# A change to a kernel

A Trainium2 kernel in raw Bass. Each change is traced through the code before it is run; then its result is given, and at the end why.

## The inputs

From the reference program:

~~~python
kernel_name = 'mk_sandwich_d1_jaxref_r4_83e46d'
_drawn_inputs = setup_inputs
def setup_inputs(seed: int=0):
    np.random.seed(seed)
    _w = jnp.asarray
    def _L0_attn_setup():
        import jax, jax.numpy as jnp
        import numpy as np
        D_MODEL = 256
        NUM_HEADS = 16
        HEAD_DIM = D_MODEL // NUM_HEADS
        key = jax.random.key(seed)
        ks = jax.random.split(key, 5)
        B, S = (1, 1024)
        scale = 0.02
        return {'x': jax.random.normal(ks[0], (B, S, D_MODEL), dtype=jnp.float32), 'w_q': jax.random.normal(ks[1], (D_MODEL, D_MODEL), dtype=jnp.float32) * scale, 'w_k': jax.random.normal(ks[2], (D_MODEL, D_MODEL), dtype=jnp.float32) * scale, 'w_v': jax.random.normal(ks[3], (D_MODEL, D_MODEL), dtype=jnp.float32) * scale, 'w_o': jax.random.normal(ks[4], (D_MODEL, D_MODEL), dtype=jnp.float32) * scale}
    _L0_attn_in = _L0_attn_setup()
    def _L0_ffn_setup():
        import jax, jax.numpy as jnp
        import numpy as np
        DIM = 256
        def _reference_tuple_inner(x, W_r, W_k, W_v, mu_r, mu_k):
            B, T, C = x.shape
            x_prev = jnp.concatenate([jnp.zeros((B, 1, C), x.dtype), x[:, :-1, :]], axis=1)
            xr = mu_r * x + (1.0 - mu_r) * x_prev
            xk = mu_k * x + (1.0 - mu_k) * x_prev
            r = jax.nn.sigmoid(jnp.einsum('btc,dc->btd', xr, W_r))
            k = jnp.einsum('btc,dc->btd', xk, W_k)
            k_act = jnp.square(jax.nn.relu(k))
            out = r * jnp.einsum('btc,dc->btd', k_act, W_v)
            new_state = x[:, -1, :]
            return (out, new_state)
        key = jax.random.key(seed)
        ks = jax.random.split(key, 6)
        B, T, C = (8, 512, DIM)
        x = jax.random.normal(ks[0], (B, T, C), dtype=jnp.float32)
        s = 1.0 / np.sqrt(C)
        W_r = jax.random.uniform(ks[1], (C, C), jnp.float32, -s, s)
        W_k = jax.random.uniform(ks[2], (C, C), jnp.float32, -s, s)
        W_v = jax.random.uniform(ks[3], (C, C), jnp.float32, -s, s)
        mu_r = jax.random.uniform(ks[4], (C,), jnp.float32)
        mu_k = jax.random.uniform(ks[5], (C,), jnp.float32)
        return {'x': x, 'W_r': W_r, 'W_k': W_k, 'W_v': W_v, 'mu_r': mu_r, 'mu_k': mu_k}
    _L0_ffn_in = _L0_ffn_setup()
    _d = {'L0_attn_x': _L0_attn_in['x'], 'L0_attn_w_q': _L0_attn_in['w_q'], 'L0_attn_w_k': _L0_attn_in['w_k'], 'L0_attn_w_v': _L0_attn_in['w_v'], 'L0_attn_w_o': _L0_attn_in['w_o'], 'L0_ffn_W_r': _L0_ffn_in['W_r'], 'L0_ffn_W_k': _L0_ffn_in['W_k'], 'L0_ffn_W_v': _L0_ffn_in['W_v'], 'L0_ffn_mu_r': _L0_ffn_in['mu_r'], 'L0_ffn_mu_k': _L0_ffn_in['mu_k']}
    _x0 = _d['L0_attn_x']
    _d['L0_attn_x'] = jax.random.normal(jax.random.fold_in(jax.random.key(seed), 1), (8, 1024, 256), dtype=_x0.dtype)
    del _x0
    return _d
def setup_inputs(seed=0):
    import zlib
    import numpy as np
    out = dict(_drawn_inputs(seed))
    spreads = {}
    factors = {}
    for name, (base, spread) in spreads.items():
        noise = np.random.default_rng([zlib.crc32(name.encode()), seed]).standard_normal(out[name].shape)
        drawn = base * np.exp(spread * noise) if base else spread * noise
        out[name] = jnp.asarray(drawn.astype(out[name].dtype))
    for name, factor in factors.items():
        out[name] = (out[name] * factor).astype(out[name].dtype)
    return out
~~~

## The kernel

This version passes the check below. Parts that the changes do not touch are left out, as marked.

~~~python
from contextlib import ExitStack
import collections
import itertools
import concourse.bass as bass
import numpy as np
from concourse import mybir
F32 = mybir.dt.float32
F32R = mybir.dt.float32r
BF16 = mybir.dt.bfloat16
I32 = mybir.dt.int32
ALU = mybir.AluOpType
ACT = mybir.ActivationFunctionType
AX = mybir.AxisListType
B, S, D, H = 8, 1024, 256, 16
# ... lines 15 to 18 left out
REST = "rest"
# ... lines 20 to 23 left out
class Engine:
    def __init__(self, sem):
        self.sem, self.n, self.queue = sem, 0, []
    def op(self, fn, *waits):
        self.n += 1
        self.queue.append((fn, waits, self.sem, 1))
        return (self.sem, self.n)
    def last(self):
        return (self.sem, self.n)
    def quiet(self, fn, *waits):
        self.queue.append((fn, waits, None, 0))
    def dma(self, fn, counter, *waits):
        counter[1] += 16
        self.queue.append((fn, waits, counter[0], 16))
        return (counter[0], counter[1])
def sandwich_kernel(nc, x, wpack, consts, out):
    with ExitStack() as ctx:
        def sb(name, shape, dt=F32):
            return ctx.enter_context(nc.sbuf_tensor(name, shape, dt))
        def sem(name):
            return ctx.enter_context(nc.semaphore(name))
        WH = sb("WH", [128, 7, 2, 256], F32R)
        WL = sb("WL", [128, 7, 2, 256], F32R)
        ident = sb("ident", [128, 128])
# ... lines 48 to 50 left out
        half = sb("half", [128, 8])
        xA = sb("xA", [128, 8, 256])
        xB = [sb(f"xB{i}", [128, 4, 256]) for i in range(2)]
        xnT = [sb(f"xnT{i}", [128, 2, 1024], F32R) for i in range(2)]
        A = sb("A", [128, 1024])
        Bf = [sb(f"B{i}", [128, 1024], F32R) for i in range(2)]
        C = [sb(f"C{i}", [128, 1024], F32R) for i in range(2)]
        Z = sb("Z", [128, 2, 516])
        CC = sb("CC", [128, 2, 16, 32])
        On = sb("On", [128, 512])
        T = [sb(f"T{i}", [128, 512]) for i in range(2)]
# ... lines 62 to 68 left out
        V = [sb(f"V{i}", [128, 8, 16, 17]) for i in range(2)]
# ... lines 70 to 83 left out
        PO = ctx.enter_context(nc.psum_tensor("O", [128, 512], F32))
        PM = [ctx.enter_context(nc.psum_tensor(f"M{i}", [128, 512], F32)) for i in range(3)]
        pe, act, dve, pool = (Engine(sem(f"s_{n}")) for n in ("pe", "act", "dve", "pool"))
        sp = Engine(None)
        s_const = [sem("s_const"), 0]
        s_w = [[sem(f"s_w{i}"), 0] for i in range(4)]
        s_xa = [[sem(f"s_xa{i}"), 0] for i in range(2)]
# ... lines 91 to 97 stand in the diff
        stored, scr_read = {}, {}
        g_pe, g_dve, g_sp = sem("g_pe"), sem("g_dve"), sem("g_sp")
        state = {"xA_read": None, "qk_read": None, "ln1": {}}
        x_here = {}
        def load_xa(b):
            for g in range(2):
                x_here[b, g] = sp.dma(lambda e, g=g: e.dma_start(
                    xA[:, 4 * g:4 * g + 4, :], x[b, g * 512:g * 512 + 512, :].rearrange("(t p) c -> p t c", p=128)),
                    s_xa[g], state["xA_read"])
# ... lines 107 to 114 left out
        wide = CC[:, :, :, :].rearrange("p m y r -> p (m y r)")
        wide_here = act.dma(lambda e: e.dma_start(wide, wpack[:, 3588:4612]), s_wide)
        load_weights(act, A, "wq", "wk")
        sp.dma(lambda e: e.dma_start(ident[:, :], consts[:, 0:128]), s_const)
# ... lines 119 to 121 left out
        half_set = pool.op(lambda e: e.memset(half[:, :], -0.5))
        lines = [pool.op(lambda e, i=i: e.memset(PT[i][0:2, :, :], 1.0 - i)) for i in range(2)]
        load_weights(sp, xb_flat[0], "wv", "wo")
        load_weights(sp, xb_flat[1], "wkf", "wvf")
        load_weights(sp, T[0], "wr")
        for qd, i, a in itertools.product(range(4), range(2), range(2)):
            rows_all = sp.dma(lambda e, a=a, i=i, dst=(KS, QS)[i][qd]: e.dma_start(
# ... lines 129 to 135 left out
        for i in range(2):
            v_ones = dve.op(lambda e, i=i: e.memset(V[i][:, :, :, 16:17], 1.0))
        tk = {"acc_free": dve.op(lambda e: e.memset(PO[:, :], 1.0))}
# ... lines 139 to 157 stand in the diff
                    resting.append(work)
                    return
        freed = itertools.count()
        freed_as = [-1, -1, -1]
        def free_bank(k, d):
            bank_free[k] = [d]
            freed_at[k], freed_as[k] = step_now[0], next(freed)
        def choose(age):
            behind = set()
            banks = [k for k in range(3) if bank_free[k] is not None and step_now[0] >= freed_at[k] + age]
            banks.sort(key=lambda k: freed_as[k])
# ... lines 169 to 174 stand in the diff
                    for k in block.bank:
                        bank_free[k] = None
                    return block
                behind.add(block.chain)
            return None
        def queue(ops, *waits):
# ... lines 181 to 210 stand in the diff
                if not able:
                    return
                a = min(able, key=lambda a: took[a])
                cost, fn, waits = tile[a].pop(0)
                took[a] += cost
                if tile[a]:
                    pe.quiet(fn, *waits)
                else:
                    ends[a] = pe.op(fn, *waits)
        def step_part(age):
            fresh = not (tile[0] or tile[1])
            if fresh and not begin(age):
                return
            ends = [None, None]
            limit = [sum(op[0] for op in tile[a]) / 2 - .03 if fresh else 1e9 for a in range(2)]
            emit(*limit, ends)
            if ends[0] is not None:
                now[0].token = ends[0]
            if ends[1] is not None:
                block = now[1]
                now[1] = None
                until_rest(block.done(block.bank[0], PM[block.bank[0]], ends[1]))
        doubled = [False]
        def pump(left, age=1):
# ... lines 235 to 247 stand in the diff
                    until_rest(work)
        def rows_of(a):
            return slice(64 * a, 64 * a + 64)
        def feature_half(name, mt, moving):
            n = W_NAMES.index(name)
            def half(m, a):
                rows, out = rows_of(a), []
                for k, (c, (i, j)) in enumerate(itertools.product(range(2), TERMS)):
                    w = (WH, WL)[i][rows, n, c, mt * 128:mt * 128 + 128]
                    out.append((.216, lambda e, k=k, w=w, v=moving(j, c, rows): e.matmul(
                        m[:, :], w, v, start=(a == 0 and k == 0), stop=(a == 1 and k == 5))))
                return out
            return half
        def token_half(name, still):
            n = W_NAMES.index(name)
            def half(m, a):
                rows, out = rows_of(a), []
                for k, (t, c, (i, j)) in enumerate(itertools.product(range(2), range(2), TERMS)):
                    w = (WH, WL)[j][rows, n, c, :]
                    out.append((.117, lambda e, k=k, t=t, w=w, v=still(i, c, t, rows): e.matmul(
# ... lines 268 to 279 stand in the diff
        def borrow():
            k = lent[0] % 3
            lent[0] += 1
# ... lines 283 to 287 left out
        def copy(dst, src, *waits):
            if copier[0] == "act":
                return act.op(lambda e: e.activation(dst, src, ACT.Copy), *waits)
            return dve.op(lambda e: e.tensor_copy(dst, src), *waits)
# ... lines 292 to 297 left out
        xnt_ready = {}
        ln1_r = {}
        def ln1_stats(b, g):
            ts = range(4 * g, 4 * g + 4)
            toks = [dve.op(lambda e, t=t: e.bn_stats(st[:, t, :], xA[:, t, :]), x_here[b, g]) for t in ts]
            for t, k in zip(ts, toks):
                d = dve.op(lambda e, t=t: e.bn_aggr(mv[:, t, :], st[:, t, :]), k)
            cols = slice(4 * g, 4 * g + 4)
            p = pool.op(lambda e, cols=cols: e.tensor_scalar(ve[:, cols], mv[:, cols, 1], EPS, None, ALU.add),
                        d)
            ln1_r[g] = pool.op(lambda e, cols=cols: e.tensor_tensor(rs1[:, cols], ve[:, cols], half[:, cols],
                                                                    ALU.pow), p, half_set)
        def ln1_norm(b, g):
            for t in range(4 * g, 4 * g + 4):
# ... lines 312 to 334 stand in the diff
                return None if None in found else found
            return ready
        def p_qk(b, i, mt, n):
            cols = slice(n * 512, n * 512 + 512)
            def done(k, m, p):
                state["qk_read"] = p
                u = i if b else next(sent) % 3
                hi, lo = parts[u]
                h = copy(hi.bitcast(F32R), m[:, :], p, *part_read[u])
                d = dve.op(lambda e: e.tensor_tensor(lo.bitcast(F32R), m[:, :], hi, ALU.subtract), h)
                free_bank(k, d)
                for j in range(2):
                    dst = scr[i, 8 * mt:8 * mt + 8, i ^ j ^ 1, :, cols]
                    tok = sp.dma(lambda e, j=j, dst=dst: e.dma_start(dst, parts[u][j]), s_scr[u],
                                 (h, d)[j], *scr_read.get(mt, []))
# ... lines 350 to 356 stand in the diff
            def done(k, m, p):
                d = copy(
                    V[b % 2][:, 2 * g:2 * g + 2, :, 0:16],
# ... lines 360 to 367 stand in the diff
                state["qk_read"] = tk["B_read"] = tok
                for a in range(2):
                    rows = slice(64 * a, 64 * a + SHIFT)
                    h = act.op(lambda e, rows=rows: e.activation(dst[rows, p, cols], m[rows, :], ACT.Copy), tok)
                for a in range(2):
                    rows = slice(64 * a + 32 * i, 64 * a + 32 * i + 16)
                    d = dve.op(lambda e, rows=rows: e.tensor_tensor(dst[rows, p, cols], m[rows, :],
                                                                    dst[rows, p, cols].bitcast(F32), ALU.subtract), h)
                free_bank(k, d)
                here.setdefault((0, 0, i, n), []).append(d)
                if meanwhile:
                    meanwhile.pop(0)()
            def half(m, a):
                rows, out = rows_of(a), []
                for k, (c, (j, l)) in enumerate(itertools.product(range(2), TERMS)):
                    still = Bf[j][rows, 512 * i + 256 * c + 128 * p:512 * i + 256 * c + 128 * p + 128]
# ... lines 384 to 390 stand in the diff
            cols = slice(512 * halves[0], 512 * halves[-1] + 512)
            for i in tensors:
                dst, runs = ((QS, Q_RUNS), (KS, K_RUNS))[i]
                waits = [stored[b, qd // 2, i, n] for n in halves] + [quad_done.get((b - 1, qd)), rows_all]
                for a, (slot, j, n) in itertools.product(range(2), runs):
                    tok = sp.dma(lambda e, i=i, dst=dst, a=a, slot=slot, j=j, n=n: e.dma_start(
                        dst[qd][64 * a + 16 * slot:64 * a + 16 * (slot + n), :, cols].bitcast(F32),
                        scr[i, 4 * qd + a:4 * qd + 4:2, j:j + n, :, cols].rearrange("h j r n -> (j r) h n")),
                        counter, *waits)
            for i, n in itertools.product(tensors, halves):
                here[b, qd, i, n] = [tok]
            scr_read[qd // 2] = (scr_read.get(qd // 2, []) + [tok])[-2:]
# ... lines 403 to 406 left out
        def maxima(b, qd, hf):
# ... lines 408 to 410 left out
            all_here = here[b, qd, 0, hf] + here[b, qd, 1, 0] + here[b, qd, 1, 1]
            def on_pe(e):
                for w_ in exps + all_here + [rows_all]:
                    e.wait_ge(w_[0], w_[1])
                for u in range(16):
# ... lines 416 to 419 left out
                    for kh in range(2):
                        ins = e.matmul(PS[u % 2][:, kh, :], QS[qd][rows, p, qt * 128:qt * 128 + 128],
                                       KS[qd][rows, p, kh * 512:kh * 512 + 512], start=True, stop=True)
                    ins.then_inc(g_pe, 1)
                e.wait_ge(g_dve, 19 * n + 16)
                e.transpose(PS[0][0:16, 0, 0:128], mx[:, 0:16], ident[:, :]).then_inc(g_pe, 1)
# ... lines 426 to 456 left out
        def scores(i):
            b, qd, hf, kt = steps[i]
            if kt == 0:
                maxima(b, qd, hf)
            for p in range(2):
                waits = [rows_all, *here[b, qd, 0, hf], *here[b, qd, 1, kt // 4]]
                if (i - 1, p) in exp_of:
                    waits.append(exp_of[i - 1, p])
                for a in range(2):
                    rows = slice(64 * a, 64 * a + ROWS)
                    fn = lambda e, p=p, a=a, rows=rows: e.matmul(
                        PS[p][:, a, :], KS[qd][rows, p, kt * 128:kt * 128 + 128],
                        QS[qd][rows, p, hf * 512:hf * 512 + 512], start=True, stop=True)
                    if a == 0:
                        pe.quiet(fn, *waits)
# ... lines 472 to 477 left out
        def values(i):
            b, qd, hf, kt = steps[i]
            g = i // 8
            waits = [exp_of[i, 0], exp_of[i, 1], v_ready[b, kt // 2]]
            if kt == 0:
                waits.append(tk["acc_free"])
            for j in range(4):
                fn = lambda e, j=j: e.matmul(PO[32 * j:32 * j + 17, :], V[b % 2][:, kt, 4 * qd + j, :],
                                             PT[i % 2][:, j, :], start=(kt == 0), stop=(kt == 7))
                if j < 3:
                    pe.quiet(fn, *waits)
                    waits = []
# ... lines 490 to 495 left out
        def quad(g, qd):
            at, half = T[g % 2], qd % 2
# ... lines 498 to 511 left out
            cols = slice(512 * (qd // 2), 512 * (qd // 2) + 512)
# ... lines 513 to 517 left out
            tk["T", g % 2] = tk["cT", g // 4, qd // 2] = d
# ... lines 519 to 525 left out
        At = A[:, :].rearrange("p (t c) -> p t c", t=4)
        def have(*keys, more=()):
            def ready():
                found = [tk.get(key) for key in keys]
                return None if None in found else (*found, *(split_of[name] for name in more))
            return ready
        def norm_stats(g, src, *ready):
            toks = [dve.op(lambda e, t=t: e.bn_stats(sth[:, 2 * g + t, :], src(t)), *ready) for t in range(2)]
# ... lines 534 to 537 left out
            r = pool.op(lambda e: e.tensor_tensor(rsh[:, ts], veh[:, ts], half[:, 0:2], ALU.pow), p)
            return r, d
        def normed(n, dst, src, *waits):
            return dve.op(lambda e: e.tensor_scalar(dst, src, mvh[:, n, 0:1], rsh[:, n:n + 1],
                                                    ALU.subtract, ALU.mult), *waits)
        def o_y(u, g):
            hf = u % 2
            def done(k, m, p):
                tk["cT_read"] = p
                r, d0 = norm_stats(g, lambda t: m[:, t * 256:t * 256 + 256], p)
                yield REST
                for t in range(2):
                    d = normed(2 * g + t, At[:, 2 * g + t, :], m[:, t * 256:t * 256 + 256], r, d0,
                               tk.get("A_free"))
                free_bank(k, d)
                ts = slice(2 * g, 2 * g + 2)
                q = dve.op(lambda e: e.tensor_tensor(xB[hf][:, ts, :], xB[hf][:, ts, :], At[:, ts, :], ALU.add),
                           d, xb_ready[u])
                r, d0 = norm_stats(g, lambda t: xB[hf][:, 2 * g + t, :], q)
                yield REST
                for t in range(2):
                    n = 2 * g + t
                    d = normed(n, At[:, n, :], xB[hf][:, n, :], r, d0)
                tk["xn2", u, g] = d
# ... lines 562 to 569 stand in the diff
                    d0 = dve.op(lambda e: e.memset(Z[:, c, 0:1], 0.0), tk.get("Z_read"))
                else:
# ... lines 572 to 584 stand in the diff
                z, zp = Z[:, c, 1:513], Z[:, c, 0:512]
                cols = slice(c * 512, c * 512 + 512)
                k1, diff, f1 = borrow()
                d = dve.op(lambda e: e.tensor_tensor(diff[:, :], z, zp, ALU.subtract), *tk["z", c], *f1)
                k = dve.op(lambda e: e.scalar_tensor_tensor(
                    out=A[:, cols], in0=diff[:, :], scalar=mu[:, 2 + c:3 + c], in1=zp,
                    op0=ALU.mult, op1=ALU.add), d, tk["A_read"], c_here)
                d = copy(C[0][:, cols], A[:, cols], k, tk.get("C_read"))
                tk["xk", u, c] = side().op(lambda e: e.tensor_tensor(
                    C[1][:, cols], A[:, cols], C[0][:, cols].bitcast(F32), ALU.subtract), d)
                lent_to.append((k1, diff, k))
            def for_r(c, k1, diff, k):
                cols = slice(c * 512, c * 512 + 512)
# ... lines 598 to 601 left out
                d = copy(Bf[0][:, cols], diff[:, :], k, tk.get("B_read"))
                d = dve.op(lambda e: e.tensor_tensor(Bf[1][:, cols], diff[:, :], Bf[0][:, cols].bitcast(F32),
                                                     ALU.subtract), d)
                scratch_free[k1] = [d]
                tk["xr", u, c] = d
            for c in range(2):
                yield REST
                for_k(c)
            for c in range(2):
                yield REST
                for_r(c, *lent_to[c])
        def o_k(u, mt):
            def done(k, m, p):
                k1, r, f1 = borrow()
                d = dve.op(lambda e: e.tensor_scalar(r[:, :], m[:, :], 0.0, None, ALU.max), p, *f1)
                free_bank(k, d)
                tk["sq", mt] = k1, r, side().op(lambda e: e.tensor_tensor(r[:, :], r[:, :], r[:, :], ALU.mult), d)
                if not mt:
                    return
                yield REST
                for t in range(2):
                    part(t, p)
            def part(t, p):
                k1, r, q = tk["sq", t]
                cols = slice(t * 512, t * 512 + 512)
                d = copy(C[0][:, cols], r[:, :], q, p)
                d = dve.op(lambda e: e.tensor_tensor(C[1][:, cols], r[:, :], C[0][:, cols].bitcast(F32),
                                                     ALU.subtract), d)
                scratch_free[k1] = [d]
                tk["kact", u, t] = d
# ... lines 632 to 637 left out
        def o_r(u, g):
            def done(k, m, p):
                tk["B_read"] = p
                sg = sig_of(u, g)
                z_free = [tk["mixed", 0], tk["mixed", 1], tk["carry", 0], tk["carry", 1]]
                if u == 2 * B - 1:
                    z_free = [pv_of[len(steps) - 1]]
                d = act.op(lambda e: e.activation(sg, m[:, :], ACT.Tanh, scale=0.5), p, *z_free)
                free_bank(k, d)
                tk["sig", u, g] = d
            def still(i, c, t, rows):
                return Bf[i][rows, c * 512 + (2 * g + t) * 128:c * 512 + (2 * g + t) * 128 + 128]
            return Block("behind", token_half("wr", still), have(("xr", u, 0), ("xr", u, 1), more=("wr",)), done)
        def o_v(u, g):
            b, hf = u // 2, u % 2
            def done(k, m, p):
                tk["C_read"] = p
                cols = slice(g * 512, g * 512 + 512)
                d = dve.op(lambda e: e.scalar_tensor_tensor(
                    out=A[:, cols], in0=sig_of(u, g), scalar=1.0, in1=m[:, :], op0=ALU.add, op1=ALU.mult), p,
                    tk["sig", u, g], tk["xk", u, 0], tk["xk", u, 1])
                free_bank(k, d)
                tk["Z_read"] = d
                r, d0 = norm_stats(g, lambda t: At[:, 2 * g + t, :], d)
                yield REST
                for t in range(2):
                    n = 2 * g + t
                    d = normed(n, At[:, n, :], At[:, n, :], r, d0)
                ts = slice(2 * g, 2 * g + 2)
                q = side().op(lambda e: e.tensor_tensor(xB[hf][:, ts, :], xB[hf][:, ts, :], At[:, ts, :], ALU.add),
                              d)
                tk["A_free"] = q
                if u == 2 * B - 1:
# ... lines 671 to 676 left out
                        xB[hf][:, :, :]), s_out[hf], tk["added", hf], q)
                tk["added", hf] = q
            def still(i, c, t, rows):
# ... lines 680 to 692 stand in the diff
                if b == 1:
                    return
                b, word = b - 1, "V"
            if word[0] in "TQKVDE":
                if b == B:
                    return
                waiting.append(p_turn(b, *at) if word[0] == "T" else p_v(b, *at) if word[0] == "V" else
                               p_direct("DE".index(word[0]), *at) if word[0] in "DE" else
                               p_qk(b, "QK".index(word[0]), *at))
                if waiting[-1].ready() is not None:
                    waiting[-1].seen = step_now[0] - 1
            elif u >= 0:
                waiting.append({"y": o_y, "z": o_z, "k": o_k, "r": o_r, "v": o_v}[word[0]](u, *at))
        def split_weights(names):
            for name in names:
                n = W_NAMES.index(name)
                src, here = stage[name]
                hi = WH[:, n, :, :].rearrange("p a b -> p (a b)")
                lo = WL[:, n, :, :].rearrange("p a b -> p (a b)")
                if name == "wvf":
                    d = dve.op(lambda e, src=src: e.tensor_scalar(src, src, 0.5, None, ALU.mult), here)
                    d = copy(hi, src, d)
                else:
                    d = copy(hi, src, here)
                split_of[name] = dve.op(lambda e, lo=lo, src=src, hi=hi: e.tensor_tensor(lo, src, hi.bitcast(F32),
                                                                                      ALU.subtract), d)
        def run(words):
            for word in words.split():
                block(0, 0, word)
            run_all()
# ... lines 723 to 725 left out
        for n, m in ((0, m0), (1, m1)):
            for t in range(2):
                for k in range(2):
                    wt = stage[("wq", "wk")[n]][0][:, k * 256 + t * 128:k * 256 + t * 128 + 128]
                    fn = lambda e, m=m, t=t, k=k, wt=wt: e.matmul(m[:, t * 128:t * 128 + 128], wt, wt,
                                                                  start=(k == 0), stop=(k == 1))
                    grams = pe.op(fn, stage["wq"][1])
        keep_warm(2)
        ln1_stats(0, 0)
        ln1_norm(0, 0)
        for i in range(2):
            cols = slice(512 * i, 512 * i + 512)
# ... lines 738 to 744 stand in the diff
        gram = temp[:, 0:256]
        for t in range(2):
            d = dve.op(lambda e, t=t: e.tensor_tensor(gram[:, t * 128:t * 128 + 128],
# ... lines 748 to 758 left out
        def sum_all():
            p = pe.op(lambda e: e.matmul(m1[0:1, 0:2], ones[:, :], gsm[:, 2:4], start=True, stop=True),
                      *flagging, half_set)
            d = dve.op(lambda e: e.tensor_reduce(gsm[0:1, 4:5], m1[0:1, 0:2], AX.X, ALU.add), p)
# ... lines 763 to 774 stand in the diff
            if u == 0:
                for word in FIRST.split():
                    block(0, -1, word)
            for word in (EVEN, ODD)[hf].split():
                block(b + 1, u - 1, word)
            for s in range(32):
                i = step_now[0] = 32 * u + s
                if i + 1 < len(steps):
                    scores(i + 1)
# ... lines 784 to 790 stand in the diff
                    until_rest(work)
                resting[:0] = rested[go:]
                if u == 0 and 7 <= s < 11:
# ... lines 794 to 800 stand in the diff
                    load_xa(b + 2)
                if hf == 1 and s in LN1_AT and b + 2 < B:
                    k = LN1_AT.index(s)
                    (ln1_stats, ln1_norm)[k % 2](b + 2, k // 2)
                if b + 1 < B and hf == 1 and s in SPREAD_AT:
                    spread(b + 1, SPREAD_AT.index(s))
# ... lines 807 to 813 stand in the diff
        def play(e, eng):
            reg = None
            waited = {}
            for fn, waits, sm, by in eng.queue:
                if isinstance(waits, str):
                    if reg is None:
                        e.wait_ge(flagged[0], flagged[1])
                        reg = e.value_load(flag[0:1, 0:1], min_val=0, max_val=1)
                    with e.If(reg):
                        fn(e)
                    continue
                need = {}
                for wt in waits:
                    if wt is not None:
                        key = wt[0].name
                        if need.get(key, (None, 0))[1] < wt[1]:
                            need[key] = wt
                for key, wt in need.items():
# ... lines 832 to 834 left out
                ins = fn(e)
                if sm is not None:
# ... lines 837 to 856 left out
def kernel(**inputs):
# ... lines 858 to 861 left out
    def rows(a, order=_np.arange(256)):
# ... lines 863 to 870 left out
    wide = [w.reshape(128, 2, 256)[:, :, heads].reshape(128, 512) for w in packed[0:2]]
# ... lines 872 to 882 left out
~~~

## The check

Each version is built for the chip and then run in the instruction-level simulator with its race detector on. The run must end, and the outputs must be finite and agree with the reference within bounds. A version can fail by a data race, a semaphore race, a deadlock, NaN or inf, wrong values, a read of memory that it has not written, or a refusal by the build. The simulator fills memory that was never written with NaN and refuses most reads of bytes that still belong to an earlier tile.

## Change 1, to the kernel above

~~~diff
--- before.py
+++ after.py
@@ -91,7 +91,7 @@
         s_xb = [[sem(f"s_xb{i}"), 0] for i in range(2)]
         s_out = [[sem(f"s_out{i}"), 0] for i in range(2)]
         s_qk = [[sem(f"s_qk{i}"), 0] for i in range(4)]
-        s_first = [[sem(f"s_first{i}"), 0] for i in range(4)]
+        s_first = [[sem(f"s_first{i}"), 0] for i in range(10)]
         s_rows, s_wide = [sem("s_rows"), 0], [sem("s_wide"), 0]
         s_scr = [[sem(f"s_scr{i}"), 0] for i in range(3)]
         scr = nc.dram_tensor("scr", [2, 16, 2, 16, 1024], F32, kind="Internal").ap()
@@ -139,19 +139,18 @@
         bank_free, freed_at = [[], [], []], [-9, -9, -9]
         waiting = []
         tile, took, now = [[], []], [0.0, 0.0], [None, None]
-        turning = [None]
         step_now = [-9]
         resting = []
         class Block:
             cost, banks = 2, 1
-            def __init__(self, chain, half, ready, done, queued=()):
+            def __init__(self, chain, half, ready, done, queued=(), tokens=None):
                 self.chain, self.half, self.ready, self.done = chain, half, ready, done
-                self.seen, self.queued = None, queued
+                self.seen, self.queued, self.tokens = None, queued, tokens
         class Turn:
-            cost, banks = 2, 2
-            def __init__(self, chain, halves, ready, done):
-                self.chain, self.halves, self.ready, self.done = chain, halves, ready, done
-                self.seen, self.queued = None, ()
+            cost, banks = 1, 1
+            def __init__(self, chain, src, ready, done, tokens=None):
+                self.chain, self.src, self.ready, self.done = chain, src, ready, done
+                self.seen, self.queued, self.tokens = None, (), tokens
         def until_rest(work):
             for said in work or ():
                 if said == REST:
@@ -169,6 +168,8 @@
             for block in waiting:
                 if block.chain not in behind and block.seen is not None and step_now[0] >= block.seen + age \
                         and len(banks) >= block.banks and all(key in tk for key in block.queued):
+                    if isinstance(block, Turn) and now[0] is not None and now[0].tokens == block.tokens is not None:
+                        return None
                     waiting.remove(block)
                     block.bank = banks[:block.banks]
                     block.waits = [(*block.ready(), *bank_free[k]) for k in block.bank]
@@ -181,30 +182,23 @@
             return [(cost, fn, waits if k == 0 else ()) for k, (cost, fn) in enumerate(ops)]
         def begin(age):
             took[:] = 0.0, 0.0
-            block = turning[0]
-            if block is None:
-                block = choose(age)
-                if isinstance(block, Turn):
-                    turning[0] = block
-                    for a in range(2):
-                        tile[a] = queue(block.halves[a](PM[block.bank[a]], a), *block.waits[a])
-                    ends = [None, None]
-                    emit(1e9, 1e9, ends)
-                    block.ends = ends
-                    return False
-                now[:] = block, now[0]
-                if now[0] is not None:
-                    tile[0] = queue(now[0].half(PM[now[0].bank[0]], 0), *now[0].waits[0])
-                if now[1] is not None:
-                    tile[1] = queue(now[1].half(PM[now[1].bank[0]], 1), now[1].token)
-                return bool(tile[0] or tile[1])
-            for a in range(2):
-                tile[a] = queue(block.halves[1 - a](PM[block.bank[1 - a]], a), block.ends[1 - a])
-            ends = [None, None]
-            emit(1e9, 1e9, ends)
-            turning[0] = None
-            until_rest(block.done(block.bank, ends[1]))
-            return False
+            block = choose(age)
+            if isinstance(block, Turn):
+                k, = block.bank
+                for t in range(4):
+                    fn = lambda e, t=t: e.transpose(PM[k][:, t * 128:t * 128 + 128], block.src(t), ident[:, :])
+                    if t < 3:
+                        pe.quiet(fn, *(block.waits[0] if t == 0 else ()))
+                    else:
+                        p = pe.op(fn)
+                until_rest(block.done(k, PM[k], p))
+                return False
+            now[:] = block, now[0]
+            if now[0] is not None:
+                tile[0] = queue(now[0].half(PM[now[0].bank[0]], 0), *now[0].waits[0])
+            if now[1] is not None:
+                tile[1] = queue(now[1].half(PM[now[1].bank[0]], 1), now[1].token)
+            return bool(tile[0] or tile[1])
         def emit(limit0, limit1, ends):
             while True:
                 able = [a for a, limit in ((0, limit0), (1, limit1)) if tile[a] and took[a] < limit]
@@ -235,13 +229,13 @@
             for block in waiting:
                 if block.seen is None and block.ready() is not None:
                     block.seen = step_now[0]
-            need = sum(block.cost for block in waiting) + bool(tile[0] or tile[1]) + (turning[0] is not None)
+            need = sum(block.cost for block in waiting) + bool(tile[0] or tile[1])
             step_part(age)
             doubled[0] = not doubled[0] and need > left and step_now[0] % 32 > 9
             if doubled[0] or not left:
                 step_part(age)
         def run_all():
-            while waiting or tile[0] or tile[1] or now[0] or turning[0] or resting:
+            while waiting or tile[0] or tile[1] or now[0] or resting:
                 pump(0, 0)
                 again, resting[:] = resting[:], []
                 for work in again:
@@ -268,12 +262,6 @@
                         m[:, t * 256:t * 256 + 256], v, w, start=(a == 0 and k == 0),
                         stop=(a == 1 and k % 6 == 5), skip_group_check=True)))
                 return out
-            return half
-        def turn_half(src):
-            def half(m, a):
-                rows = rows_of(a)
-                return [(.057, lambda e, t=t: e.transpose(m[:, t * 128 + 64 * a:t * 128 + 64 * a + 64],
-                                                          src(t, rows), ident[rows, rows])) for t in range(4)]
             return half
         scratch_free = [[], [], []]
         lent = [0]
@@ -312,23 +300,18 @@
                 d = dve.op(lambda e, t=t: e.tensor_scalar(xA[:, t, :], xA[:, t, :], mv[:, t, 0:1],
                                                           rs1[:, t:t + 1], ALU.subtract, ALU.mult), ln1_r[g])
             state["ln1"][b, g] = d
-        def p_turn(b, g):
+        def p_turn(b, g, c):
             def ready():
                 return (state["ln1"][b, g], c_here) if (b, g) in state["ln1"] else None
-            def done(banks, p):
+            def done(k, m, p):
                 cols = slice(g * 512, g * 512 + 512)
                 state["xA_read"] = p
-                def split(c, k, m):
-                    d = copy(xnT[0][:, c, cols], m[:, :], p, state["qk_read"])
-                    d = dve.op(lambda e: e.tensor_tensor(xnT[1][:, c, cols], m[:, :], xnT[0][:, c, cols].bitcast(F32),
-                                                         ALU.subtract), d)
-                    free_bank(k, d)
-                    xnt_ready[b, c, g] = d
-                split(0, banks[0], PM[banks[0]])
-                yield REST
-                split(1, banks[1], PM[banks[1]])
-            return Turn("ahead", [turn_half(lambda t, rows, c=c: xA[rows, 4 * g + t, c * 128:c * 128 + 128])
-                                  for c in range(2)], ready, done)
+                d = copy(xnT[0][:, c, cols], m[:, :], p, state["qk_read"])
+                d = dve.op(lambda e: e.tensor_tensor(xnT[1][:, c, cols], m[:, :], xnT[0][:, c, cols].bitcast(F32),
+                                                     ALU.subtract), d)
+                free_bank(k, d)
+                xnt_ready[b, c, g] = d
+            return Turn("ahead", lambda t: xA[:, 4 * g + t, c * 128:c * 128 + 128], ready, done, g)
         def xnt_of(b, g, *more):
             def ready():
                 found = [xnt_ready.get((b, c, g)) for c in range(2)] + [split_of.get(name) for name in more]
@@ -350,7 +333,7 @@
                 part_read[u] = [tok]
                 stored[b, mt, i, n] = tok
             return Block("ahead", feature_half(("wq", "wk")[i], mt, lambda j, c, rows: xnT[j][rows, c, cols]),
-                         xnt_of(b, n, "wk"), done)
+                         xnt_of(b, n, "wk"), done, tokens=n)
         def p_v(b, g):
             def still(i, c, t, rows):
                 return xnT[i][rows, c, (2 * g + t) * 128:(2 * g + t) * 128 + 128]
@@ -360,8 +343,10 @@
                     m[:, :].rearrange("p (t h r) -> p t h r", t=2, h=16), p, v_read.get(b - 2), v_ones)
                 free_bank(k, d)
                 v_ready[b, g] = d
+                if meanwhile:
+                    meanwhile.pop(0)()
                 state["qk_read"] = p
-            return Block("ahead", token_half("wv", still), xnt_of(b, g // 2, "wv"), done)
+            return Block("ahead", token_half("wv", still), xnt_of(b, g // 2, "wv"), done, tokens=g // 2)
         def p_direct(i, p, n):
             cols, dst = slice(n * 512, n * 512 + 512), (QS, KS)[i][0]
             def done(k, m, tok):
@@ -384,7 +369,7 @@
                     out.append((.216, lambda e, k=k, still=still, v=xnT[l][rows, c, cols]: e.matmul(
                         m[:, :], still, v, start=(a == 0 and k == 0), stop=(a == 1 and k == 5))))
                 return out
-            return Block("ahead", half, xnt_of(0, n, "wide"), done)
+            return Block("ahead", half, xnt_of(0, n, "wide"), done, tokens=n)
         meanwhile = []
         def spread(b, qd, tensors=(0, 1), halves=(0, 1), counter=None):
             counter = counter or s_qk[qd]
@@ -562,8 +547,8 @@
             def still(i, c, t, rows):
                 return cT[i][rows, c * 512 + (2 * g + t) * 128:c * 512 + (2 * g + t) * 128 + 128]
             return Block("behind", token_half("wo", still), have(("cT", u, 0), ("cT", u, 1), more=("wr",)), done)
-        def o_z(u):
-            def part(c, k, m, p):
+        def o_z(u, c):
+            def done(k, m, p):
                 d = copy(Z[:, c, 1:513], m[:, :], p, tk.get("Z_read"), *(part_read[2] if u == 0 else ()))
                 free_bank(k, d)
                 if u % 2 == 0:
@@ -572,13 +557,10 @@
                     d0 = dve.op(lambda e: e.tensor_copy(Z[:, c, 0:1], carry[:, c:c + 1]), tk["carry", c])
                 tk["carry", c] = dve.op(lambda e: e.tensor_copy(carry[:, c:c + 1], Z[:, c, 512:513]), d, d0)
                 tk["z", c] = [d, d0]
-            def done(banks, p):
-                tk["A_read"] = p
-                for c in range(2):
-                    part(c, banks[c], PM[banks[c]], p)
-                yield from mix(u)
-            return Turn("behind", [turn_half(lambda t, rows, c=c: At[rows, t, c * 128:c * 128 + 128])
-                                   for c in range(2)], have(("xn2", u, 0), ("xn2", u, 1)), done)
+                if c:
+                    tk["A_read"] = p
+                    yield from mix(u)
+            return Turn("behind", lambda t: At[:, t, c * 128:c * 128 + 128], have(("xn2", u, 0), ("xn2", u, 1)), done)
         def mix(u):
             lent_to = []
             def for_k(c):
@@ -680,13 +662,13 @@
                 return C[i][rows, c * 512 + (2 * g + t) * 128:c * 512 + (2 * g + t) * 128 + 128]
             return Block("behind", token_half("wvf", still), have(("kact", u, 0), ("kact", u, 1), more=("wvf",)), done,
                          (("sig", u, g),))
-        FIRST = "Q00 K00 V2 K01 V3 Q10 K10 Q11 K11 Q01"
-        EVEN = "W3 T0 y0 y1 T1 z k0 k1 r0 r1 v0 v1 Q00 K00 Q01 K01"
-        ODD = "y0 y1 z k0 k1 r0 r1 v0 v1 Q10 K10 Q11 K11 V0 V1 V2"
+        FIRST = "Q00 K00 V2 K01 V3 Q10 K10 K11 Q01 Q11"
+        EVEN = "W3 T00 T01 y0 y1 T10 T11 z0 z1 k0 k1 r0 r1 v0 v1 Q00 K00 Q01 K01"
+        ODD = "y0 y1 z0 z1 k0 k1 r0 r1 v0 v1 Q10 K10 Q11 K11 V0 V1 V2"
         LN1_AT = (2, 6, 13, 16)
         SPREAD_AT = (12, 18, 26)
-        FIRST_SPREADS = {3: [(1, (0, 1), (0,), s_first[0])], 6: [(1, (1,), (1,), s_first[1])], 9: [(2,)], 10: [(3,)],
-                         16: [(0, (0,), (1,), s_first[2]), (1, (0,), (1,), s_first[3])]}
+        FIRST_SPREADS = {3: [(1, (0, 1), (0,))], 6: [(1, (1,), (1,))], 7: [(2, (0, 1), (0,))], 8: [(2, (1,), (1,))],
+                         10: [(3, (0, 1), (0,)), (3, (1,), (1,))], 16: [(qd, (0,), (1,)) for qd in range(4)]}
         def block(b, u, word):
             at = [int(d) for d in word[1:]]
             if word[0] == "W":
@@ -738,7 +720,7 @@
             d = copy(Bf[0][:, cols], wide[:, cols], wide_here)
             split_of["wide"] = tk["CC_read"] = dve.op(lambda e, cols=cols: e.tensor_tensor(
                 Bf[1][:, cols], wide[:, cols], Bf[0][:, cols].bitcast(F32), ALU.subtract), d)
-        run("T0")
+        run("T00 T01")
         keep_warm(2)
         ln1_stats(0, 1)
         ks, temp, fs = borrow()
@@ -763,12 +745,11 @@
             flagging[:] = [dve.op(lambda e: e.tensor_scalar(flag[0:1, 0:1], gsm[0:1, 4:5], 255.5, None, ALU.is_lt),
                                   d)]
         meanwhile[:] = [lambda: ln1_norm(0, 1), lambda: (split_weights(["wv"]), sum_heads()),
-                       sum_all]
-        run("D00 E00 D10 E10 T1 V0 V1 E01 E11")
+                       sum_all, lambda: None, lambda: split_weights(["wq", "wk"])]
+        run("D00 E00 D10 E10 T10 T11 V0 V1 E01 E11")
         flagged, = flagging
         load_xa(1)
         scores(0)
-        split_weights(["wq", "wk"])
         copier[0] = "dve"
         for u in range(2 * B):
             b, hf = u // 2, u % 2
@@ -784,7 +765,8 @@
                 if s == 12:
                     load_xb(u)
                 rested, resting[:] = resting[:], []
-                pump(0 if u == 0 and s < 10 else 32 - s)
+                age = 1 if b + 1 < B else 2
+                pump(0 if u == 0 and s < 9 else 32 - s, age)
                 values(i)
                 go = 2
                 for work in rested[:go]:
@@ -794,7 +776,7 @@
                     split_weights([("wr", "wo", "wkf", "wvf")[s - 7]])
                 if u == 0:
                     for work in FIRST_SPREADS.get(s, ()):
-                        spread(0, *work)
+                        spread(0, *work, s_first.pop())
                 if u == 0 and s in (2, 3, 4, 5):
                     (ln1_stats, ln1_norm)[s % 2](1, s // 2 - 1)
                 if b + 2 < B and (hf, s) == (0, 20):
@@ -807,7 +789,7 @@
             if b + 1 < B and hf == 1:
                 spread(b + 1, 3)
         copier[0] = "act"
-        for word in "y0 y1 z k0 k1 r0 r1 v0 v1".split():
+        for word in "y0 y1 z0 z1 k0 k1 r0 r1 v0 v1".split():
             block(B, 2 * B - 1, word)
         run_all()
         program = ctx.enter_context(nc.Block())
~~~

### Trace

1. Hunks in order.
- `s_first` grows from 4 to 10 semaphores.
- `turning` goes. `Block` gains `tokens`. `Turn` takes one bank, cost 1.
- `choose` returns None for a Turn whose `tokens` equal those of the pending block `now[0]`.
- `begin` issues four full 128x128 transposes into one PM bank.
- `need` and `run_all` drop `turning`, and `turn_half` goes.
- `p_turn(b, g, c)` splits one c into xnT. `tokens` is added to the qk, V and direct blocks.
- V's `done` also pops `meanwhile`.
- `o_z(u, c)` handles one c, and c=1 sets `A_read` and runs `mix`.
- Word lists and `FIRST_SPREADS` change. `split_weights(["wq","wk"])` moves into `meanwhile`. The double pump ends at s<9, and the last batch uses age 2.

2. Are the new transposes legal? Each reads `xA[:, 4g+t, c*128:+128]` or `At[...]`, F32 [128,128], with `ident` [128,128] F32, and writes PM columns t*128..+128. Four fill 512 fp32, exactly one 2 KiB bank. The lambda closes over `k` and `block`, locals of that one `begin` call which do not change before the return, so late binding is harmless. Only the fourth increments. The Trainium skill's TensorE page states that matmuls complete in program order, so `p` covers all four.

3. Bank conflict: can a Turn hit a bank still in use? The pending block's bank is None in `bank_free`, so it cannot be chosen. A freed bank carries the token that freed it in `block.waits`, put on the t=0 transpose. The later half of the pending block writes its own bank and waits on `now[1].token`. Closed.

4. Does a Turn overwrite xnT under a pending second half? `p_turn` writes columns g after `state["qk_read"]`, set only in `done`. A pending block has half 1 still to issue. If it reads columns g, `now[0].tokens == block.tokens` returns None, then `now[:] = None, now[0]` issues that half, and its `done` sets `qk_read`. Example EVEN: V3 pending has tokens 1; T00 and T01 (tokens 0) pass it; T10 is held. Every xnT reader (`p_qk` n, `p_v` g//2, `p_direct` n) carries tokens. The None return still makes progress, so `run_all` does not spin.

5. z: c=0 copies to Z[:,0], c=1 to Z[:,1]; `done` is a generator either way and `until_rest` exhausts it. Could A be rewritten between z0 and z1? `for_k` runs only out of z1's `mix`, waiting `tk["A_read"] = p` of z1, later on PE than z0. `tk["z", 0]` exists by then. z has tokens None, so the chained comparison is False. No gap.

6. Startup. `run("T00 T01")` needs ln1(0,0), already present. Then the pops are D00 → ln1_norm(0,1), E00 → wv split and sum_heads, D10 → sum_all, E10 → nothing, V0 → wq/wk split. T10 becomes ready after D00's done, V0 after the wv split. `flagged, = flagging` finds its entry after the third pop. The list has five items and six poppers come before E01, or five up to V0, so "wk" exists before FIRST. The split reads A earlier than before; A's later writers are DVE ops in unit 1, which wait on DVE tokens (`d0` in `o_y`) later than the split's subtract, which waited for the copy. Lines setting m1 and sum_heads are left out; their pop positions are unchanged.

7. `FIRST_SPREADS` reads `stored[...]`, where a late block would be a KeyError. A block takes two `step_part` calls (`limit` is half when fresh). For s 0..8 there are two calls a step, so FIRST index i starts at s=i and finishes at s=i+1. Q00 s1, K00 s2: spread at 3. K01 (3) s4: spread at 6. Q10 (5) s6, K10 (6) s7: spread at 7, after that step's pump. K11 (7) s8: spread at 8, again after the pump. Q01 (8) starts at s8 and Q11 (9) at s9.

8. From s=9 there is one call a step, since need is about 12 against left 22. Q11 half 0 takes s9 and s10, finishing Q01 at s10. T00 s11, T01 s12; T10 is held against Q11 (tokens 1), so Q11's second half takes s13 and s14 and `stored[0,1,0,1]` exists at s14. Spread at 16 finds it. T10 s15, T11 s16, before `load_xa(2)` at s=20, so `xA_read` is the right token. Banks: one pending, one freed a step earlier, one spare.

9. Semaphore counts: 1+1+1+1+2+4 = 10 pops, exactly the list. Each spread owns a counter and `here` holds its last, full total, so no partial count is waited on. That satisfies the DMA page's warning about shared in-flight semaphores.

10. `scr_read` keeps only the last two tokens per mt. Are the dropped reads of scr unordered with batch 1's stores? For mt=1 the kept ones are the s16 spreads of qd2 and qd3. The dropped s7..s10 tokens are in `here`, waited for by scores(16..31) on PE. Batch 1's Q10 comes in ODD, later on PE, and its store waits on a copy that waits on `p`. For mt=0, the s3 and s6 tokens are awaited by scores of qd1 (from s=7); batch 1's Q00 starts at s17, after the s16 spreads are recorded. Ordered.

11. Scores keys: qd1 is needed at s=7, qd2 at s=15, qd3 at s=23, Q half 1 from s=31. All are assigned earlier.

12. Steady EVEN: `values` needs `v_ready[b,3]` at s=6. V3 half 0 takes s0,s1; T00 s2; T01 s3; then y0, or None, runs V3's second half at s4,s5. That is one step spare. The earlier Turn also took two calls here, so this is no tighter, and totals per unit stay 32 calls. In the last batch no `p_turn` Turn is queued; block() sets `seen = step_now - 1`, so V3 passes age 2 at s0 if a bank was freed two steps back, and may start as late as s3.

13. Age 2 in the last two units delays the behind chain: y1 done about s9, v1 spilling slightly past s31. Keys are by u, chain order holds, and `run_all` drains the rest. `cT_read` must be fresh when quads rewrite cT; those lines are left out. A normal EVEN unit already finishes y1 about s11, so s9 is earlier. `borrow` slot 0 is reused at k1, after `for_r(0)` has resumed.

14. Weighing: no fault follows from the printed lines. The riskiest new access is the write of xnT columns with a half-issued block pending, closed by the `now[0].tokens == block.tokens` test. The next is the tight spreads at s=7 and 8, closed because the pump precedes them. The forecast is a pass, with residual risk in hidden schedule lines.

Verdict before the run: it passes the check (chance of passing: 82 in 100).

### Result

The version passed the check.

## Why change 1 passed

A near version failed with a data race:

~~~text
RaceCondition: Single-core race (core 0)
READ(xnT0) without proper synchronization with prior op WRITE(xnT0) which is DVE instruction #115, but this READ is only synchronized with DVE instructions through #114.
Prior Instruction I-5070 : DVE TensorCopy wait:S[s_pe]>=106 out=[dt.float32r@xnT0_set+1536:[[2048, 128], [1, 512]]] in=[dt.float32@M0_set:[[512, 128], [1, 512]]]  update:S[s_dve]++1
Current Instruction I-11503 :  PE Matmult out=[dt.float32@M1_set:[[512, 128], [1, 512]]] in=[dt.float32r@xnT0_set+132608:[[2048, 64], [1, 512]], dt.float32r@WH_set+229760:[[3584, 64], [1, 128]]] start_tensor_calc=False stop_tensor_calc=False tile_size=(64, 128) tile_position=(64, 0) 
~~~

From that version to this one:

~~~diff
--- before.py
+++ after.py
@@ -144,12 +144,12 @@
         class Block:
             cost, banks = 2, 1
-            def __init__(self, chain, half, ready, done, queued=()):
+            def __init__(self, chain, half, ready, done, queued=(), tokens=None):
                 self.chain, self.half, self.ready, self.done = chain, half, ready, done
-                self.seen, self.queued = None, queued
+                self.seen, self.queued, self.tokens = None, queued, tokens
         class Turn:
             cost, banks = 1, 1
-            def __init__(self, chain, src, ready, done):
+            def __init__(self, chain, src, ready, done, tokens=None):
                 self.chain, self.src, self.ready, self.done = chain, src, ready, done
-                self.seen, self.queued = None, ()
+                self.seen, self.queued, self.tokens = None, (), tokens
         def until_rest(work):
             for said in work or ():
@@ -169,4 +169,6 @@
                 if block.chain not in behind and block.seen is not None and step_now[0] >= block.seen + age \
                         and len(banks) >= block.banks and all(key in tk for key in block.queued):
+                    if isinstance(block, Turn) and now[0] is not None and now[0].tokens == block.tokens is not None:
+                        return None
                     waiting.remove(block)
                     block.bank = banks[:block.banks]
@@ -310,5 +312,5 @@
                 free_bank(k, d)
                 xnt_ready[b, c, g] = d
-            return Turn("ahead", lambda t: xA[:, 4 * g + t, c * 128:c * 128 + 128], ready, done)
+            return Turn("ahead", lambda t: xA[:, 4 * g + t, c * 128:c * 128 + 128], ready, done, g)
         def xnt_of(b, g, *more):
             def ready():
@@ -332,5 +334,5 @@
                 stored[b, mt, i, n] = tok
             return Block("ahead", feature_half(("wq", "wk")[i], mt, lambda j, c, rows: xnT[j][rows, c, cols]),
-                         xnt_of(b, n, "wk"), done)
+                         xnt_of(b, n, "wk"), done, tokens=n)
         def p_v(b, g):
             def still(i, c, t, rows):
@@ -345,5 +347,5 @@
                     meanwhile.pop(0)()
                 state["qk_read"] = p
-            return Block("ahead", token_half("wv", still), xnt_of(b, g // 2, "wv"), done)
+            return Block("ahead", token_half("wv", still), xnt_of(b, g // 2, "wv"), done, tokens=g // 2)
         def p_direct(i, p, n):
             cols, dst = slice(n * 512, n * 512 + 512), (QS, KS)[i][0]
@@ -368,5 +370,5 @@
                         m[:, :], still, v, start=(a == 0 and k == 0), stop=(a == 1 and k == 5))))
                 return out
-            return Block("ahead", half, xnt_of(0, n, "wide"), done)
+            return Block("ahead", half, xnt_of(0, n, "wide"), done, tokens=n)
         meanwhile = []
         def spread(b, qd, tensors=(0, 1), halves=(0, 1), counter=None):
~~~

The code decides this. Turns now use one bank and can be chosen while a block's second half is still unissued, and `p_turn` overwrites `xnT` after waiting on `p` of its own transposes, which come before that half, and on `state["qk_read"]`, which is set in a block's `done`. A half-issued block has not set it. The line `now[0].tokens == block.tokens is not None` makes `choose` return None, so `begin` issues the pending half before that Turn.

The near version lacks this test. In its message the DVE copy writes `xnT0_set+1536`, which is c=1, columns 512 on. The Matmult reads `xnT0_set+132608` = 64×2048+1536, the same columns from partition 64, so it is a second half. `WH_set+229760` = 64×3584+384 gives weight 0, c=1, mt=1. `W_NAMES` is left out; with wq first in it, as the order of the other printed lines suggests, that is the second half of Q11. The likely schedule is unit 0: Q11's first half goes at steps 9 and 10, T00 and T01 follow, then T10 and T11 of batch 1 replace the columns before Q11's remaining half is queued. PE had synchronized only through DVE #114, while the write is #115. Ordering that pair alone would still give Q11 the next batch's values (not run). With the test, Q11 finishes at step 14, and T10 and T11 run at 15 and 16.

On a chip. No chip run of this version is shown, and a pass in the simulator leaves that open.

The trace in hindsight. The forecast was right. Step 4 decided it: it names the unset `qk_read` and the test that holds the Turn. Step 8 found the block in the near version's message, Q11, held against T10; the write that the message names has c=1 and so is T11's, which follows T10 in the same chain. Step 13 has one false detail, "`borrow` slot 0 is reused at k1". `borrow` is `lent[0] % 3`, a startup call has already advanced it, and each unit borrows four times, so the slot rotates; k1 gets whichever slot `for_k(0)` had. The recounts of ten pops, 32 calls per unit, and the `FIRST` step numbers agree with the code. Steps 6 and 13 rest partly on left-out lines, and the timings of the last batch in steps 12 and 13 are estimates. For the checker, the result settles the doubts about `cT_read`, early spreads and late V3.

To carry over. When a scheduler may insert an operand-overwriting job between two halves of a block, check that the overwrite's wait covers the unissued half; a token set only at completion does not, so find the line that forces the half out first.
